# Rescheduling the per-step slots across TensorE, ScalarE and VectorE in the PNA layer kernel, with finer waits for the table look-ups

A Trainium2 kernel in raw Bass, reviewed for correctness before it was run.

## The reference

~~~python
import numpy as np
import jax
import jax.numpy as jnp
def _softmax(x, axis=-1):
    return jax.nn.softmax(x, axis=axis)
def _gelu(x):
    return jax.nn.gelu(x, approximate=True)
def _silu(x):
    return jax.nn.silu(x)
def _sigmoid(x):
    return jax.nn.sigmoid(x)
def _layernorm(x, axis=-1, eps=1e-05):
    m = jnp.mean(x, axis=axis, keepdims=True)
    v = jnp.var(x, axis=axis, keepdims=True)
    return (x - m) / jnp.sqrt(v + eps)
def _scatter_add(tgt, idx, src, axis=0):
    return tgt.at[idx].add(src)
def _segment_sum(src, seg, n):
    return jax.ops.segment_sum(src, seg, n)
kernel_name = 'mk_adj_resnorm_d1_adj_r2_c1aaba'
def setup_inputs(seed: int=0):
    np.random.seed(seed)
    _w = jnp.asarray
    def _rec_inputs():
        import jax
        import jax.numpy as jnp
        _gk = jax.random.key(seed)
        x = -0.003407 + 1.001 * jax.random.normal(jax.random.fold_in(_gk, 1), (32, 256, 64), jnp.float32)
        _a = jax.random.bernoulli(jax.random.fold_in(_gk, 2), 0.0625, (32, 256, 256))
        _a = jnp.logical_or(_a, jnp.swapaxes(_a, -1, -2))
        _a = jnp.logical_or(_a, jnp.eye(256, dtype=bool))
        _af = _a.astype(jnp.float32)
        adj = _af
        return (x, adj)
    x, adj = _rec_inputs()
    def _L0_gnn_setup():
        import jax, jax.numpy as jnp
        import numpy as np
        B, N, DIN, DOUT = (8, 128, 64, 64)
        AVG_D_LOG = 4.86
        EPS = 1e-05
        NEG_BIG = 1000000000.0
        N_AGG, N_SCALE = (4, 3)
        def _pna_forward(x, adj, W_pre, b_pre, W_post, b_post):
            n = adj.shape[1]
            h_i = jnp.broadcast_to(x[:, :, None, :], (x.shape[0], n, n, x.shape[-1]))
            h_j = jnp.broadcast_to(x[:, None, :, :], (x.shape[0], n, n, x.shape[-1]))
            h_cat = jnp.concatenate([h_i, h_j], axis=-1)
            h_mod = jnp.einsum('bnme,ed->bnmd', h_cat, W_pre) + b_pre
            deg = adj.sum(-1)
            deg_safe = jnp.maximum(deg, 1.0)[..., None]
            mask = (adj > 0)[..., None]
            s1 = jnp.einsum('bnm,bnmd->bnd', adj, h_mod)
            mean = s1 / deg_safe
            s2 = jnp.einsum('bnm,bnmd->bnd', adj, h_mod * h_mod)
            var = jax.nn.relu(s2 / deg_safe - mean * mean)
            std = jnp.sqrt(var + EPS)
            mx = jnp.max(jnp.where(mask, h_mod, -NEG_BIG), axis=2)
            mn = jnp.min(jnp.where(mask, h_mod, NEG_BIG), axis=2)
            m = jnp.concatenate([mean, mx, mn, std], axis=-1)
            log_deg = jnp.log(deg + 1.0)[..., None]
            amp = m * (log_deg / AVG_D_LOG)
            att = m * (AVG_D_LOG / jnp.maximum(log_deg, EPS))
            m_all = jnp.concatenate([m, amp, att], axis=-1)
            m_cat = jnp.concatenate([x, m_all], axis=-1)
            return jnp.einsum('bne,ed->bnd', m_cat, W_post) + b_post
        key = jax.random.key(seed)
        k1, k2, k3, k4, k5, k6 = jax.random.split(key, 6)
        inp = jax.random.normal(k1, (B, N, DIN), dtype=jnp.float32)
        adj = jax.random.randint(k2, (B, N, N), 0, 2).astype(jnp.float32)
        W_pre = jax.random.normal(k3, (2 * DIN, DIN), dtype=jnp.float32) / np.sqrt(2 * DIN)
        b_pre = jnp.zeros((DIN,), dtype=jnp.float32)
        post_in = (N_AGG * N_SCALE + 1) * DIN
        W_post = jax.random.normal(k4, (post_in, DOUT), dtype=jnp.float32) / np.sqrt(post_in)
        b_post = jnp.zeros((DOUT,), dtype=jnp.float32)
        return {'input': inp, 'adj': adj, 'W_pre': W_pre, 'b_pre': b_pre, 'W_post': W_post, 'b_post': b_post}
    _L0_gnn_all = _L0_gnn_setup()
    _L0_gnn_in = {k: v for k, v in _L0_gnn_all.items() if k in ('W_pre', 'b_pre', 'W_post', 'b_post')}
    del _L0_gnn_all
    return {'x': x, 'adj': adj, 'L0_gnn_W_pre': _L0_gnn_in['W_pre'], 'L0_gnn_b_pre': _L0_gnn_in['b_pre'], 'L0_gnn_W_post': _L0_gnn_in['W_post'], 'L0_gnn_b_post': _L0_gnn_in['b_post']}
def reference(x, adj, L0_gnn_W_pre, L0_gnn_b_pre, L0_gnn_W_post, L0_gnn_b_post):
    import jax
    import jax.numpy as jnp
    def _L0_gnn_ref(input, adj, W_pre, b_pre, W_post, b_post):
        import jax, jax.numpy as jnp
        import numpy as np
        B, N, DIN, DOUT = (8, 128, 64, 64)
        AVG_D_LOG = 4.86
        EPS = 1e-05
        NEG_BIG = 1000000000.0
        N_AGG, N_SCALE = (4, 3)
        def _pna_forward(x, adj, W_pre, b_pre, W_post, b_post):
            n = adj.shape[1]
            h_i = jnp.broadcast_to(x[:, :, None, :], (x.shape[0], n, n, x.shape[-1]))
            h_j = jnp.broadcast_to(x[:, None, :, :], (x.shape[0], n, n, x.shape[-1]))
            h_cat = jnp.concatenate([h_i, h_j], axis=-1)
            h_mod = jnp.einsum('bnme,ed->bnmd', h_cat, W_pre) + b_pre
            deg = adj.sum(-1)
            deg_safe = jnp.maximum(deg, 1.0)[..., None]
            mask = (adj > 0)[..., None]
            s1 = jnp.einsum('bnm,bnmd->bnd', adj, h_mod)
            mean = s1 / deg_safe
            s2 = jnp.einsum('bnm,bnmd->bnd', adj, h_mod * h_mod)
            var = jax.nn.relu(s2 / deg_safe - mean * mean)
            std = jnp.sqrt(var + EPS)
            mx = jnp.max(jnp.where(mask, h_mod, -NEG_BIG), axis=2)
            mn = jnp.min(jnp.where(mask, h_mod, NEG_BIG), axis=2)
            m = jnp.concatenate([mean, mx, mn, std], axis=-1)
            log_deg = jnp.log(deg + 1.0)[..., None]
            amp = m * (log_deg / AVG_D_LOG)
            att = m * (AVG_D_LOG / jnp.maximum(log_deg, EPS))
            m_all = jnp.concatenate([m, amp, att], axis=-1)
            m_cat = jnp.concatenate([x, m_all], axis=-1)
            return jnp.einsum('bne,ed->bnd', m_cat, W_post) + b_post
        return _pna_forward(input, adj, W_pre, b_pre, W_post, b_post)
    x = _layernorm(x + _L0_gnn_ref(x, adj, L0_gnn_W_pre, L0_gnn_b_pre, L0_gnn_W_post, L0_gnn_b_post), axis=-1)
    return x
_drawn_inputs = setup_inputs
def setup_inputs(seed=0):
    import zlib
    import numpy as np
    out = dict(_drawn_inputs(seed))
    spreads = {'L0_gnn_b_pre': (0.0, 0.1), 'L0_gnn_b_post': (0.0, 0.1)}
    factors = {}
    for name, (base, spread) in spreads.items():
        noise = np.random.default_rng([zlib.crc32(name.encode()), seed]).standard_normal(out[name].shape)
        drawn = base * np.exp(spread * noise) if base else spread * noise
        out[name] = jnp.asarray(drawn.astype(out[name].dtype))
    for name, factor in factors.items():
        out[name] = (out[name] * factor).astype(out[name].dtype)
    return out
~~~

## The kernel before

This version passed the check below.

~~~python
from contextlib import ExitStack
import numpy as np
import concourse.bass as bass
from concourse import mybir
F32 = mybir.dt.float32
F32R = mybir.dt.float32r
BF16 = mybir.dt.bfloat16
ALU = mybir.AluOpType
ACT = mybir.ActivationFunctionType
AX = mybir.AxisListType
P = 128
B, N, D = 32, 256, 64
H = N // P
K = 5
S = 2 ** K
ROWS = 2 * S
TILES = P // ROWS
GH = -(-P // K)
G = H * GH
R = G // TILES
PAD = GH * K
RH = R // H
FILLS = R // 2
TFILLS = -(-R // 4)
J = 3
AVG_D_LOG = 4.86
EPS = 1e-05
EMPTY = -1e9
CH = 4
CHUNKS = B // CH
T_SLOTS = (1, 3, 4, 5, 7, 8, 9)
STATS = 9
STORE_LAG = 6
DEG_SMALL = 4
LOOP_FIRST, UNROLL = 8, 4
LOOP_TRIPS = (B - LOOP_FIRST) // UNROLL
def constants():
    sign = np.zeros((P, RH, TILES, 2, S), np.float32)
    for g in range(GH):
        for i in range(min(K, P - K * g)):
            for s in range(S):
                sign[K * g + i, g // TILES, g % TILES, :, s] = 1.0 if s >> i & 1 else -1.0
    bias = np.array([[1.0 - bin(s % S).count("1")] for s in range(P)], np.float32)
    return np.eye(P, dtype=np.float32), sign.reshape(P, -1), bias
def pna_layer(nc, x, adj, w_pre, b_pre, w_post, b_post, ident_in, sign_in, bias_in, out):
    with ExitStack() as ctx:
        def sb(name, shape, dt=F32):
            return ctx.enter_context(nc.sbuf_tensor(name, shape, dt))
        def sem(name):
            return ctx.enter_context(nc.semaphore(name))
        ident = sb("ident", [P, P])
        sign_f = sb("sign_f", [P, RH, P])
        sign = sb("sign", [P, RH, P], BF16)
        hot_bias = sb("hot_bias", [P, 1])
        w_pq = sb("w_pq", [D + 1, 2 * D])
        w_qq = sb("w_qq", [D, 2 * D])
        w_pT = sb("w_pT", [D, D + 1])
        w_fold = sb("w_fold", [D, 2, J, D])
        w_sum = sb("w_sum", [D, J, D])
        w_x = sb("w_x", [D + 1, J, D])
        w_x0 = sb("w_x0", [D + 1, D])
        w_ms = sb("w_ms", [P, J, D])
        w_mx = sb("w_mx", [P, J, D])
        w_mean = sb("w_mean", [P, 3, J])
        adj_all = sb("adj_all", [P, 2, CH, H, N])
        deg = sb("deg", [P, B * H])
        deg1 = sb("deg1", [P, B * H])
        deg_safe = sb("deg_safe", [P, B * H])
        deg_inv = sb("deg_inv", [P, B * H])
        deg_part = sb("deg_part", [P, B * H])
        scaler = sb("scaler", [P, B * H, 2])
        x_in = [sb(f"x_in{i}", [P, H, D]) for i in range(2)]
        adj_in = [sb(f"adj_in{i}", [P, H, N]) for i in range(2)]
        adjT = [sb(f"adjT{i}", [P, H, N]) for i in range(2)]
        mask = [sb(f"mask{i}", [P, H, N], BF16) for i in range(2)]
        xT = [sb(f"xT{i}", [D + 1, H, PAD]) for i in range(4)]
        pq = [sb(f"pq{i}", [P, H, 3, D]) for i in range(2)]
        table = [sb(f"table{i}", [P, G, S]) for i in range(2)]
        parts = [sb(f"parts{i}", [P, G, 2, S]) for i in range(2)]
        tableT = [sb(f"tableT{i}", [P, R, P], F32R) for i in range(2)]
        hot = [sb(f"hot{i}", [P, R, N], F32R) for i in range(2)]
        acc = [sb(f"acc{i}", [P, 2, 2, N]) for i in range(2)]
        folded = sb("folded", [P, 2, N])
        best = [sb(f"best{i}", [P, N]) for i in range(2)]
        uv = [sb(f"uv{i}", [P, H, 2, D]) for i in range(2)]
        pool_a = sb("pool_a", [P, H, D])
        pool_b = sb("pool_b", [P, H, D])
        pool_c = sb("pool_c", [P, H, D])
        var = [sb(f"var{i}", [P, H, D]) for i in range(2)]
        ms = [sb(f"ms{i}", [P, H, 2, D]) for i in range(2)]
        msT = [sb(f"msT{i}", [P, H, P]) for i in range(4)]
        z = [sb(f"z{i}", [P, H, J, D]) for i in range(2)]
        zs = sb("zs", [P, H, 2, D])
        y1 = sb("y1", [P, H, D])
        y = [sb(f"y_out{i}", [P, H, D]) for i in range(2)]
        y_sq = sb("y_sq", [P, H, D])
        sumsq = sb("sumsq", [P, 2, H])
        root = sb("root", [P, 2, H])
        rstd = sb("rstd", [P, 2, H])
        result = [sb(f"result{i}", [P, H, D]) for i in range(2)]
        eps_col = sb("eps_col", [P, 1])
        ps_main = [ctx.enter_context(nc.psum_tensor(f"ps_main{i}", [P, 2, 2, N], F32)) for i in range(2)]
        ps_hot = [ctx.enter_context(nc.psum_tensor(f"ps_hot{i}", [P, 2, N], F32)) for i in range(2)]
        ps_a = ctx.enter_context(nc.psum_tensor("ps_a", [P, 4 * P], F32))
        ps_b = ctx.enter_context(nc.psum_tensor("ps_b", [P, 4 * P], F32))
        s_const = sem("const_loaded")
        s_x = [sem(f"x_loaded{i}") for i in range(2)]
        s_adj = [sem(f"adj_loaded{i}") for i in range(2)]
        s_all = [sem(f"adj_chunk_loaded{i}") for i in range(2)]
        s_out = [sem(f"stored{i}") for i in range(2)]
        s_fill = sem("fills_done")
        s_setup = sem("setup_step")
        s_setup_pe = sem("setup_pe")
        s_signs = sem("signs_ready")
        s_deg = sem("deg_step")
        s_log = sem("log_ready")
        s_adjT_ps = sem("adjT_in_psum")
        s_xT_ps = sem("xT_in_psum")
        s_q_ps = sem("q_in_psum")
        s_pq_ps = sem("pq_in_psum")
        s_tabT_ps = sem("tableT_in_psum")
        s_hot_ps = sem("hot_in_psum")
        s_sum_ps = sem("sums_in_psum")
        s_msT_ps = sem("msT_in_psum")
        s_z_ps = sem("z_in_psum")
        s_round = sem("round_in_psum")
        s_adjT = sem("adjT_ready")
        s_xT = sem("xT_ready")
        s_p = sem("p_ready")
        s_pq = sem("pq_ready")
        s_tabT = sem("tableT_ready")
        s_hot = sem("hot_ready")
        s_uv = sem("uv_ready")
        s_std = sem("std_ready")
        s_msT = sem("msT_ready")
        s_acc0 = sem("acc_started")
        s_z = sem("z_copied")
        s_sq = sem("sumsq_ready")
        s_root = sem("root_ready")
        s_tab = sem("table_step")
        s_upper = sem("upper_parts_ready")
        s_acc = sem("acc_step")
        s_fold = sem("fold_step")
        s_rstd = sem("rstd_ready")
        s_go_x = sem("go_x_transposes")
        s_go_mask = sem("go_mask")
        s_go_var = sem("go_var")
        s_mask = sem("mask_ready")
        s_lower = sem("lower_parts_ready")
        s_stat = sem("stats_step")
        s_y = sem("y_step")
        s_res = sem("result_ready")
        def wait(eng, s, value):
            if not isinstance(value, int) or value > 0:
                eng.wait_ge(s, value)
        def half(b, c):
            return 8 * b + (16 - 8 * (c % 2))
        def at(s, n):
            return isinstance(s, int) and s == n
        def steps(eng, one_step):
            def has(s):
                return "".join(n for i, n in enumerate("PQMZ") if 0 <= s - i < B)
            for s in range(LOOP_FIRST):
                one_step(s, s % 4, has(s))
            with eng.Fori(0, LOOP_TRIPS) as i:
                for u in range(UNROLL):
                    one_step(UNROLL * i + (LOOP_FIRST + u), u, "PQMZ")
            for s in range(B, B + 3):
                one_step(s, s % 4, has(s))
        x_rows = x.rearrange("b (p t) d -> b p t d", t=H)
        adj_rows = adj.rearrange("b (p t) m -> b p t m", t=H)
        out_rows = out.rearrange("b (p t) d -> b p t d", t=H)
        post = w_post[D:, :].rearrange("(j k d) o -> k d j o", j=J, k=4)
        CONST_LOADS = 15
        FILLED = 13
        SET_UP = 21
        DEG_FIRST = 1 + DEG_SMALL
        DEG_ALL = CHUNKS + 2 * DEG_SMALL
        block = ctx.enter_context(nc.Block())
        @block.sync
        def _(sp):
            def load(b, c):
                wait(sp, s_adjT_ps, b - 1)
                sp.dma_start(adj_in[c % 2][:], adj_rows[b]).then_inc(s_adj[c % 2], 16)
                wait(sp, s_xT_ps, b - 1)
                sp.dma_start(x_in[c % 2][:], x_rows[b]).then_inc(s_x[c % 2], 16)
            loads = [
                (ident[:], ident_in), (sign_f[:].rearrange("p r c -> p (r c)"), sign_in), (hot_bias[:], bias_in),
                (w_pq[0:D, 0:D], w_pre[0:D, :]), (w_pq[D:D + 1, 0:D], b_pre.rearrange("(a d) -> a d", a=1)),
                (w_pq[0:D, D:2 * D], w_pre[D:2 * D, :]), (w_qq[:, 0:D], w_pre[D:2 * D, :]),
                (w_x0[0:D, :], w_post[0:D, :]), (w_x0[D:D + 1, :], b_post.rearrange("(a d) -> a d", a=1)),
                (w_ms[0:D, :, :], post[0]), (w_ms[D:2 * D, :, :], post[3]),
                (w_mx[0:D, :, :], post[1]), (w_mx[D:2 * D, :, :], post[2]),
                (w_fold[:, 0, :, :], post[1]), (w_fold[:, 1, :, :], post[2]),
            ]
            assert len(loads) == CONST_LOADS
            sp.dma_start(*loads[0]).then_inc(s_const, 16)
            load(0, 0)
            for dst, src in loads[1:]:
                sp.dma_start(dst, src).then_inc(s_const, 16)
            load(1, 1)
            for c in range(CHUNKS):
                if c >= 2:
                    sp.wait_ge(s_deg, 1 if c == 2 else 1 + DEG_SMALL + c - 2)
                sp.dma_start(adj_all[:, c % 2], adj_rows[CH * c:CH * c + CH].rearrange("b p t m -> p b t m")) \
                    .then_inc(s_all[c % 2], 16)
                if c in (1, 3):
                    load((c + 3) // 2, (c + 3) // 2)
            def store(b, c):
                wait(sp, s_res, b + 1)
                sp.dma_start(out_rows[b], result[c % 2][:]).then_inc(s_out[c % 2], 16)
            for b in range(UNROLL, 2 * UNROLL):
                load(b, b % 4)
                if b >= STORE_LAG:
                    store(b - STORE_LAG, (b - STORE_LAG) % 4)
            with sp.Fori(0, B // UNROLL - 2) as i:
                for u in range(UNROLL):
                    load(UNROLL * i + (2 * UNROLL + u), u)
                    store(UNROLL * i + (2 * UNROLL + u - STORE_LAG), (u - STORE_LAG) % 4)
            for b in range(B - STORE_LAG, B):
                store(b, b % 4)
            for c in range(2):
                sp.wait_ge(s_out[c], 16 * B // 2)
        @block.tensor
        def _(pe):
            wait(pe, s_const, 16 * CONST_LOADS)
            wait(pe, s_fill, FILLED)
            pe.transpose(ps_b[0:D, 0:D + 1], w_pq[:, 0:D], ident[0:D + 1, 0:D + 1]).then_inc(s_setup_pe, 1)
            pe.wait_ge(s_setup, 2)
            pe.matmul(ps_b[0:D + 1, 0:J * D], w_pT[:], w_sum[:].rearrange("d j o -> d (j o)"), start=True, stop=True) \
                .then_inc(s_setup_pe, 1)
            def adj_transposes(b, c):
                wait(pe, s_adj[c % 2], half(b, c))
                wait(pe, s_pq, b)
                wait(pe, s_tabT, TFILLS * (b - 1))
                for k in range(H):
                    for t in range(H):
                        last = pe.transpose(ps_a[:, (k * H + t) * P:(k * H + t + 1) * P],
                                            adj_in[c % 2][:, t, k::H], ident[:])
                last.then_inc(s_adjT_ps, 1)
            def x_transposes(b, c):
                wait(pe, s_x[c % 2], half(b, c))
                wait(pe, s_adjT, b + 1)
                wait(pe, s_tabT, TFILLS * (b - 1) + 1)
                pe.sem_inc(s_go_x, 1)
                for t in range(H):
                    last = pe.transpose(ps_a[0:D, t * P:(t + 1) * P], x_in[c % 2][:, t, :], ident[:])
                last.then_inc(s_xT_ps, 1)
            def q_rows(b, c):
                wait(pe, s_xT, b + 1)
                wait(pe, s_msT, b - 1)
                wait(pe, s_uv, b)
                wait(pe, s_z, b - 2)
                pe.matmul(ps_b[:, 0:H * PAD], w_qq[:], xT[c % 4][0:D].rearrange("d t m -> d (t m)"),
                          start=True, stop=True).then_inc(s_q_ps, 1)
            def pq_nodes(b, c):
                wait(pe, s_xT, b + 1)
                wait(pe, s_tabT, TFILLS * (b - 1) + 4)
                for t in range(H):
                    last = pe.matmul(ps_a[:, t * P:(t + 1) * P], xT[c % 4][:, t, 0:P], w_pq[:], start=True, stop=True)
                last.then_inc(s_pq_ps, 1)
            def hot_rows(b, c, f):
                wait(pe, s_hot, FILLS * b + f - 1)
                for r in range(2 * f, 2 * f + 2):
                    last = pe.matmul(ps_hot[(c + f) % 2][:, r % 2, :], sign[:, r % RH, :], mask[c % 2][:, r // RH, :],
                                     start=True, stop=True)
                last.then_inc(s_hot_ps, 1)
            def table_transposes(b, c, f, has):
                if f == 0:
                    wait(pe, s_lower, b + 1)
                if "P" in has:
                    if f == 0:
                        wait(pe, s_adjT, b + 2)
                    elif f == 1:
                        wait(pe, s_xT, b + 2)
                    elif f == 4:
                        wait(pe, s_pq, b + 2)
                wait(pe, s_tabT, TFILLS * b + f)
                for r in range(4 * f, min(4 * f + 4, R)):
                    last = pe.transpose(ps_a[:, (r % 4) * P:(r % 4 + 1) * P],
                                        parts[c % 2][:, TILES * r:TILES * r + TILES].rearrange("p g a s -> p (g a s)"),
                                        ident[:])
                last.then_inc(s_tabT_ps, 1)
            def neighbour_sums(b, c):
                wait(pe, s_adjT, b + 1)
                wait(pe, s_pq, b + 1)
                wait(pe, s_msT, b)
                wait(pe, s_tab, K * (b + 1))
                for t in range(H):
                    for k in range(H):
                        last = pe.matmul(ps_b[:, t * P:(t + 1) * P], adjT[c % 2][:, k, t * P:(t + 1) * P],
                                         pq[c % 2][:, k, 1:3, :].rearrange("p a d -> p (a d)"),
                                         start=(k == 0), stop=(k == H - 1))
                last.then_inc(s_sum_ps, 1)
            def look_up(b, c, f):
                if f == 2:
                    wait(pe, s_acc0, b + 1)
                elif f > 2:
                    wait(pe, s_acc, (FILLS - 1) * b + f - 2)
                else:
                    wait(pe, s_acc, (FILLS - 1) * (b - 1) + FILLS - 2 + f)
                if f == 0:
                    wait(pe, s_tabT, TFILLS * (b + 1))
                    wait(pe, s_hot, FILLS * (b + 1))
                for r in range(2 * f, 2 * f + 2):
                    for j in range(TILES):
                        rows = slice(ROWS * j, ROWS * (j + 1))
                        last = pe.matmul(ps_main[(c + f) % 2][:, j, r % 2, :], tableT[c % 2][rows, r, :],
                                         hot[c % 2][rows, r, :], start=True, stop=True)
                last.then_inc(s_round, 1)
            def ms_transposes(b, c, has):
                wait(pe, s_std, b + 1)
                if "P" in has:
                    wait(pe, s_tab, K * (b + 2))
                wait(pe, s_uv, b + 1)
                wait(pe, s_z, b - 1)
                for t in range(H):
                    last = pe.transpose(ps_b[:, t * P:(t + 1) * P], ms[c % 2][:, t].rearrange("p a d -> p (a d)"), ident[:])
                last.then_inc(s_msT_ps, 1)
            def z_nodes(b, c, has):
                wait(pe, s_z, b)
                wait(pe, s_msT, min(b + 2, B) if isinstance(b, int) else b + 2)
                if "Q" in has:
                    wait(pe, s_uv, b + 3)
                wait(pe, s_fold, 2 * (b + 1))
                for t in range(H):
                    zt = ps_b[:, t * J * D:(t + 1) * J * D]
                    pe.matmul(zt, xT[c % 4][:, t, 0:P], w_x[:].rearrange("d j o -> d (j o)"), start=True, stop=False)
                    pe.matmul(zt, msT[c % 4][:, t, :], w_ms[:].rearrange("d j o -> d (j o)"), start=False, stop=False)
                    last = pe.matmul(zt, best[c % 2][:, t * P:(t + 1) * P], w_mx[:].rearrange("d j o -> d (j o)"),
                                     start=False, stop=True)
                last.then_inc(s_z_ps, 1)
            def one_step(s, c, has):
                p, q, m, n = s, s - 1, s - 2, s - 3
                if at(s, 1):
                    pe.wait_ge(s_signs, 1)
                if at(s, 3):
                    pe.wait_ge(s_setup, SET_UP)
                for f in range(FILLS):
                    if "M" in has:
                        look_up(m, c - 2, f)
                    if "P" in has and f == 0:
                        adj_transposes(p, c)
                    if "Q" in has:
                        if f == 0:
                            neighbour_sums(q, c - 1)
                            wait(pe, s_mask, s)
                        hot_rows(q, c - 1, f)
                    if "Z" in has and f == 2:
                        z_nodes(n, c - 3, has)
                    if "P" in has and f == 2:
                        x_transposes(p, c)
                    if "P" in has and f == 4:
                        q_rows(p, c)
                    if "P" in has and f == 6:
                        pq_nodes(p, c)
                    if "Q" in has and f in T_SLOTS:
                        table_transposes(q, c - 1, T_SLOTS.index(f), has)
                    if "Q" in has and f == 11:
                        ms_transposes(q, c - 1, has)
            pe.wait_ge(s_setup, 3)
            steps(pe, one_step)
        @block.scalar
        def _(act):
            def adjT_copy(b, c):
                wait(act, s_adjT_ps, b + 1)
                wait(act, s_sum_ps, b - 1)
                wait(act, s_mask, b - 1)
                nc.scalar.activation(adjT[c % 2][:].rearrange("p k n -> p (k n)"), ps_a[:], ACT.Copy).then_inc(s_adjT, 1)
            def xT_copy(b, c):
                wait(act, s_xT_ps, b + 1)
                wait(act, s_z_ps, b - 3)
                nc.scalar.activation(xT[c % 4][0:D, :, 0:P], ps_a[0:D, 0:H * P].rearrange("p (t m) -> p t m", t=H),
                                     ACT.Copy).then_inc(s_xT, 1)
            def pq_copy(b, c):
                wait(act, s_pq_ps, b + 1)
                wait(act, s_sum_ps, b - 1)
                wait(act, s_stat, STATS * (b - 1))
                src = ps_a[:, 0:H * P].rearrange("p (t a d) -> p t a d", t=H, a=2)
                nc.scalar.activation(pq[c % 2][:, :, 0:2, :], src, ACT.Copy).then_inc(s_p, 1)
                nc.scalar.activation(pq[c % 2][:, :, 2, :], src[:, :, 1, :], ACT.Square).then_inc(s_pq, 1)
            def hot_copy(b, c, f):
                wait(act, s_hot_ps, FILLS * b + f + 1)
                if f == 0:
                    wait(act, s_round, FILLS * (b - 1))
                nc.scalar.activation(hot[c % 2][:, 2 * f:2 * f + 2, :], ps_hot[(c + f) % 2][:], ACT.Relu,
                                     bias=hot_bias[:, 0:1]).then_inc(s_hot, 1)
            def tableT_copy(b, c, f):
                wait(act, s_tabT_ps, TFILLS * b + f + 1)
                n = min(4, R - 4 * f)
                nc.scalar.activation(tableT[c % 2][:, 4 * f:4 * f + n, :],
                                     ps_a[:, 0:n * P].rearrange("p (r m) -> p r m", m=P), ACT.Copy).then_inc(s_tabT, 1)
            def uv_copy(b, c):
                wait(act, s_sum_ps, b + 1)
                wait(act, s_stat, STATS * (b - 1))
                for t in range(H):
                    last = nc.scalar.activation(uv[c % 2][:, t].rearrange("p a d -> p (a d)"), ps_b[:, t * P:(t + 1) * P],
                                                ACT.Copy, scale=deg_inv[:, bass.ds(H * b + t, 1)])
                last.then_inc(s_uv, 1)
            def std_root(b, c):
                wait(act, s_stat, STATS * (b + 1))
                nc.scalar.activation(ms[c % 2][:, :, 1, :], var[c % 2][:], ACT.Sqrt, bias=eps_col[:, 0:1]) \
                    .then_inc(s_std, 1)
            def msT_copy(b, c):
                wait(act, s_msT_ps, b + 1)
                wait(act, s_z_ps, b - 3)
                nc.scalar.activation(msT[c % 4][:].rearrange("p t n -> p (t n)"), ps_b[:, 0:H * P], ACT.Copy) \
                    .then_inc(s_msT, 1)
            def start_acc(b, c):
                wait(act, s_round, FILLS * b + 1)
                wait(act, s_fold, 2 * (b - 1))
                nc.scalar.activation(acc[c % 2][:], ps_main[c % 2][:], ACT.Copy).then_inc(s_acc0, 1)
            def z_copy(b, c):
                wait(act, s_z_ps, b + 1)
                wait(act, s_y, 3 * (b - 1))
                nc.scalar.activation(z[c % 2][:].rearrange("p t j o -> p (t j o)"), ps_b[:, 0:H * J * D], ACT.Copy) \
                    .then_inc(s_z, 1)
            def square_sums(b, c):
                wait(act, s_y, 3 * (b + 1))
                wait(act, s_root, b - 1)
                for t in range(H):
                    nc.scalar.activation(y_sq[:, t, :], y[c % 2][:, t, :], ACT.Square, accum_out=sumsq[:, c % 2, t:t + 1]) \
                        .then_inc(s_sq, 1)
            def norm_root(b, c):
                wait(act, s_sq, H * (b + 1))
                wait(act, s_rstd, b - 1)
                nc.scalar.activation(root[:, c % 2, :], sumsq[:, c % 2, :], ACT.Sqrt, bias=eps_col[:, 0:1],
                                     scale=1.0 / D).then_inc(s_root, 1)
            def logs(first, last, count):
                wait(act, s_deg, count)
                nc.scalar.activation(scaler[:, first:last, 0], deg1[:, first:last], ACT.Ln).then_inc(s_log, 1)
            def one_step(s, c, has):
                p, q, m, n = s, s - 1, s - 2, s - 3
                if at(s, 1):
                    logs(0, H * CH, DEG_FIRST)
                if at(s, 3):
                    logs(H * CH, H * B, DEG_ALL)
                for f in range(FILLS):
                    if "M" in has and f == 0:
                        start_acc(m, c - 2)
                    if "P" in has and f == 0:
                        adjT_copy(p, c)
                    if "Q" in has and f == 0:
                        uv_copy(q, c - 1)
                    if "Q" in has:
                        hot_copy(q, c - 1, f)
                    if "Z" in has and f == 2:
                        z_copy(n, c - 3)
                    if "P" in has and f == 2:
                        xT_copy(p, c)
                    if "P" in has and f == 6:
                        pq_copy(p, c)
                    if "Q" in has and f in T_SLOTS:
                        tableT_copy(q, c - 1, T_SLOTS.index(f))
                    if "Z" in has and f == 6:
                        square_sums(n, c - 3)
                    if "Z" in has and f == 7:
                        norm_root(n, c - 3)
                    if "Q" in has and f == 8:
                        std_root(q, c - 1)
                    if "Q" in has and f == 11:
                        msT_copy(q, c - 1)
            act.wait_ge(s_const, 16 * CONST_LOADS)
            act.wait_ge(s_fill, FILLED)
            nc.scalar.activation(sign[:], sign_f[:], ACT.Copy).then_inc(s_signs, 1)
            steps(act, one_step)
        @block.vector
        def _(dve):
            def table_step(b, c, i):
                if i == 0:
                    wait(dve, s_q_ps, b + 1)
                    wait(dve, s_lower, b - 1)
                wait(dve, s_tab, K * b + i)
                low = table[c % 2][:, :, 0:1 << i]
                node = ps_b[:, 0:H * PAD].rearrange("p (g i) -> p g i", i=K)[:, :, i:i + 1].to_broadcast([P, G, 1 << i])
                nc.vector.tensor_tensor(table[c % 2][:, :, 1 << i:2 << i], low, node, ALU.max).then_inc(s_tab, 1)
            def upper_parts(b, c):
                wait(dve, s_tab, K * (b + 1))
                wait(dve, s_tabT_ps, TFILLS * (b - 1))
                nc.vector.tensor_copy(parts[c % 2][:, :, 0, :].bitcast(F32R), table[c % 2][:]).then_inc(s_upper, 1)
            def take_round(b, c, r):
                wait(dve, s_round, FILLS * b + r + 1)
                if r == 1:
                    wait(dve, s_acc0, b + 1)
                else:
                    wait(dve, s_acc, (FILLS - 1) * b + r - 1)
                a = acc[c % 2][:]
                nc.vector.tensor_tensor(a, ps_main[(c + r) % 2][:], a, ALU.max).then_inc(s_acc, 1)
            def fold(b, c):
                wait(dve, s_acc, (FILLS - 1) * (b + 1))
                wait(dve, s_z_ps, b - 1)
                wait(dve, s_fold, 2 * b)
                a = acc[c % 2]
                nc.vector.tensor_tensor(folded[:], a[:, 0], a[:, 1], ALU.max).then_inc(s_fold, 1)
                wait(dve, s_fold, 2 * b + 1)
                nc.vector.tensor_tensor(best[c % 2][:], folded[:, 0, :], folded[:, 1, :], ALU.max).then_inc(s_fold, 1)
            def norm_inverse(b, c):
                wait(dve, s_root, b + 1)
                wait(dve, s_res, b - 1)
                nc.vector.reciprocal(rstd[:, c % 2, :], root[:, c % 2, :]).then_inc(s_rstd, 1)
            done = [0]
            def degree_chunk(c):
                wait(dve, s_all[c % 2], 16 * (c // 2 + 1))
                nc.vector.tensor_reduce(deg[:, H * CH * c:H * CH * (c + 1)], adj_all[:, c % 2].rearrange("p b t m -> p (b t) m"),
                                        AX.X, ALU.add).then_inc(s_deg, 1)
                done[0] += 1
            def degree_small(a, b):
                for out_, op in ((deg1, lambda: nc.vector.tensor_scalar(deg1[:, a:b], deg[:, a:b], 1.0, None, ALU.add)),
                                 (deg_safe, lambda: nc.vector.tensor_scalar(deg_safe[:, a:b], deg[:, a:b], 1.0, None, ALU.max)),
                                 (deg_inv, lambda: nc.vector.reciprocal(deg_inv[:, a:b], deg_safe[:, a:b])),
                                 (deg_part, lambda: nc.vector.tensor_tensor(deg_part[:, a:b], deg[:, a:b], deg_inv[:, a:b],
                                                                            ALU.mult))):
                    dve.wait_ge(s_deg, done[0])
                    op().then_inc(s_deg, 1)
                    done[0] += 1
            def inverse_logs(a, b, n):
                dve.wait_ge(s_log, 3 * n + 1)
                nc.vector.tensor_scalar(scaler[:, a:b, 1], scaler[:, a:b, 0], EPS, None, ALU.max).then_inc(s_log, 1)
                dve.wait_ge(s_log, 3 * n + 2)
                nc.vector.reciprocal(scaler[:, a:b, 1], scaler[:, a:b, 1]).then_inc(s_log, 1)
            setups = [0]
            def link(ins):
                setups[0] += 1
                ins.then_inc(s_setup, 1)
                dve.wait_ge(s_setup, setups[0])
            def setup_weights():
                dve.wait_ge(s_const, 16 * CONST_LOADS)
                dve.wait_ge(s_fill, FILLED)
                dve.wait_ge(s_setup_pe, 1)
                link(nc.vector.tensor_copy(w_pT[:], ps_b[0:D, 0:D + 1]))
                link(nc.vector.tensor_tensor(w_sum[:], w_fold[:, 0], w_fold[:, 1], ALU.add))
                dve.wait_ge(s_setup_pe, 2)
                link(nc.vector.tensor_copy(w_x[:], ps_b[0:D + 1, 0:J * D].rearrange("d (j o) -> d j o", j=J)))
                link(nc.vector.tensor_tensor(w_x0[0:D, :], w_x0[0:D, :], ident[0:D, 0:D], ALU.add))
                link(nc.vector.tensor_tensor(w_x[:, 0, :], w_x[:, 0, :], w_x0[:], ALU.add))
                link(nc.vector.tensor_scalar(w_mx[D:2 * D], w_mx[D:2 * D], -1.0, None, ALU.mult))
                for i, w in enumerate((w_x, w_ms, w_mx)):
                    k = w.shape[0]
                    link(nc.vector.tensor_scalar(w[:, 1, :], w[:, 1, :], 1.0 / AVG_D_LOG, None, ALU.mult))
                    link(nc.vector.tensor_scalar(w[:, 2, :], w[:, 2, :], AVG_D_LOG, None, ALU.mult))
                    link(nc.vector.tensor_reduce(w_mean[0:k, i, :], w[:], AX.X, ALU.add))
                    link(nc.vector.tensor_scalar(w_mean[0:k, i, :], w_mean[0:k, i, :], 1.0 / D, None, ALU.mult))
                    link(nc.vector.tensor_tensor(w[:], w[:], w_mean[0:k, i, :].unsqueeze(2).to_broadcast([k, J, D]),
                                                 ALU.subtract))
            def one_step(s, c, has):
                p, q, m, n = s, s - 1, s - 2, s - 3
                if at(s, 1):
                    degree_chunk(0)
                    degree_small(0, H * CH)
                    inverse_logs(0, H * CH, 0)
                for r in range(FILLS):
                    if "M" in has and r:
                        take_round(m, c - 2, r)
                    if "P" in has and 5 <= r < 5 + K:
                        table_step(p, c, r - 5)
                    if "P" in has and r == 5 + K:
                        upper_parts(p, c)
                    if "Z" in has and r == 8:
                        norm_inverse(n, c - 3)
                    if at(s, 2) and r % 2 == 0 and 2 <= r:
                        degree_chunk(r // 2)
                        if r // 2 == 6:
                            degree_chunk(7)
                            degree_small(H * CH, H * B)
                    if at(s, 3) and r == 4:
                        inverse_logs(H * CH, H * B, 1)
                if "M" in has:
                    fold(m, c - 2)
            setup_weights()
            steps(dve, one_step)
        @block.gpsimd
        def _(pool):
            fills = [(w_pq[D:D + 1, D:2 * D], 0.0), (eps_col[:], EPS),
                     (table[0][:, :, 0:1], EMPTY), (table[1][:, :, 0:1], EMPTY)]
            for i in range(4):
                fills += [(xT[i][0:D, :, P:PAD], 0.0), (xT[i][D:D + 1], 1.0)]
            for i, (dst, value) in enumerate(fills):
                wait(pool, s_fill, i)
                nc.gpsimd.memset(dst, value).then_inc(s_fill, 1)
            pool.wait_ge(s_fill, len(fills))
            pool.wait_ge(s_const, 16 * CONST_LOADS)
            nc.gpsimd.tensor_scalar(w_qq[:, D:2 * D], w_qq[:, 0:D], -1.0, None, ALU.mult).then_inc(s_fill, 1)
            assert len(fills) + 1 == FILLED
            def neighbours(b, c):
                wait(pool, s_adjT, b + 1)
                wait(pool, s_hot_ps, FILLS * (b - 1))
                pool.sem_inc(s_go_mask, 1)
                nc.gpsimd.tensor_scalar(mask[c % 2][:], adjT[c % 2][:], 0.0, None, ALU.is_gt).then_inc(s_mask, 1)
            def statistics(b, c):
                wait(pool, s_uv, b + 1)
                wait(pool, s_msT_ps, b - 1)
                wait(pool, s_std, b - 1)
                u, v = uv[c % 2][:, :, 0, :], uv[c % 2][:, :, 1, :]
                p, mean = pq[c % 2][:, :, 0, :], ms[c % 2][:, :, 0, :]
                part = deg_part[:, bass.ds(H * b, H)].unsqueeze(2).to_broadcast([P, H, D])
                tensors = ((pool_a[:], p, part, ALU.mult), (mean, pool_a[:], u, ALU.add),
                           (pool_a[:], p, pool_a[:], ALU.subtract), (pool_b[:], mean, u, ALU.add),
                           (pool_b[:], pool_a[:], pool_b[:], ALU.mult), (pool_c[:], u, u, ALU.mult),
                           (pool_c[:], v, pool_c[:], ALU.subtract), (pool_c[:], pool_c[:], pool_b[:], ALU.add))
                for i, (dst, a, b_, op) in enumerate(tensors):
                    wait(pool, s_stat, STATS * b + i)
                    nc.gpsimd.tensor_tensor(dst, a, b_, op).then_inc(s_stat, 1)
                wait(pool, s_stat, STATS * b + len(tensors))
                pool.sem_inc(s_go_var, 1)
                nc.gpsimd.tensor_scalar(var[c % 2][:], pool_c[:], 0.0, None, ALU.max).then_inc(s_stat, 1)
            def lower_parts(b, c):
                wait(pool, s_upper, b + 1)
                wait(pool, s_tabT_ps, TFILLS * (b - 1))
                nc.gpsimd.tensor_tensor(parts[c % 2][:, :, 1, :], table[c % 2][:], parts[c % 2][:, :, 0, :], ALU.subtract) \
                    .then_inc(s_lower, 1)
            def scaled_sum(b, c):
                wait(pool, s_z, b + 1)
                wait(pool, s_y, 3 * b)
                scale = scaler[:, bass.ds(H * b, H), :].unsqueeze(3).to_broadcast([P, H, 2, D])
                nc.gpsimd.tensor_tensor(zs[:], z[c % 2][:, :, 1:3, :], scale, ALU.mult).then_inc(s_y, 1)
                wait(pool, s_y, 3 * b + 1)
                nc.gpsimd.tensor_tensor(y1[:], z[c % 2][:, :, 0, :], zs[:, :, 0, :], ALU.add).then_inc(s_y, 1)
                wait(pool, s_y, 3 * b + 2)
                wait(pool, s_res, b - 1)
                nc.gpsimd.tensor_tensor(y[c % 2][:], y1[:], zs[:, :, 1, :], ALU.add).then_inc(s_y, 1)
            def normalise(b, c):
                wait(pool, s_rstd, b + 1)
                wait(pool, s_out[c % 2], half(b, c) - 16)
                nc.gpsimd.tensor_tensor(result[c % 2][:], y[c % 2][:], rstd[:, c % 2, :].unsqueeze(2).to_broadcast([P, H, D]),
                                        ALU.mult).then_inc(s_res, 1)
            def one_step(s, c, has):
                if "Q" in has:
                    if at(s, 1):
                        pool.wait_ge(s_deg, DEG_FIRST)
                    if at(s, 3):
                        pool.wait_ge(s_deg, DEG_ALL)
                    statistics(s - 1, c - 1)
                if "P" in has:
                    neighbours(s, c)
                if "Z" in has:
                    if at(s, 3):
                        pool.wait_ge(s_log, 6)
                    scaled_sum(s - 3, c - 3)
                    normalise(s - 3, c - 3)
                if "P" in has:
                    lower_parts(s, c)
            steps(pool, one_step)
_INS = ["x", "adj", "L0_gnn_W_pre", "L0_gnn_b_pre", "L0_gnn_W_post", "L0_gnn_b_post"]
def kernel(**inputs):
    import numpy as _np
    import concourse.bacc as _bacc
    from concourse import mybir as _mybir
    from concourse.bass_utils import run_bass_kernel_spmd as _run
    nc = _bacc.Bacc("TRN2", target_bir_lowering=False, num_devices=1)
    arrays, args = {}, []
    given = [(name, inputs[name]) for name in _INS] + list(zip(("ident", "sign", "bias"), constants()))
    for name, a in given:
        a = _np.ascontiguousarray(a)
        arrays[f"in_{name}_dram"] = a
        args.append(nc.dram_tensor(f"in_{name}_dram", a.shape, _mybir.dt.from_np(a.dtype), kind="ExternalInput").ap())
    args.append(nc.dram_tensor("out_0_dram", (B, N, D), F32, kind="ExternalOutput").ap())
    pna_layer(nc, *args)
    r = _run(nc, [arrays], core_ids=[0])
    return r.results[0]["out_0_dram"]
~~~

## The change

The change redistributes work over the 13 slots of each pipeline step. Adjacency and x transposes, table transposes and normalisation work all move to later slots, and the output product is split over two slots. The look-up no longer waits in slot 0 for a whole batch of `hot` and `tableT`; each slot waits only for the rows it reads. The waits guarding `ps_a` are rewritten for its new order of users, so that TensorE stalls less at the start of a step.

~~~diff
--- before.py
+++ after.py
@@ -27,9 +27,9 @@
 EPS = 1e-05
 EMPTY = -1e9
 CH = 4
 CHUNKS = B // CH
-T_SLOTS = (1, 3, 4, 5, 7, 8, 9)
+T_SLOTS = (4, 6, 7, 8, 9, 10, 11)
 STATS = 9
 STORE_LAG = 6
 DEG_SMALL = 4
 LOOP_FIRST, UNROLL = 8, 4
@@ -240,9 +240,8 @@
                 last.then_inc(s_adjT_ps, 1)
             def x_transposes(b, c):
                 wait(pe, s_x[c % 2], half(b, c))
                 wait(pe, s_adjT, b + 1)
-                wait(pe, s_tabT, TFILLS * (b - 1) + 1)
                 pe.sem_inc(s_go_x, 1)
                 for t in range(H):
                     last = pe.transpose(ps_a[0:D, t * P:(t + 1) * P], x_in[c % 2][:, t, :], ident[:])
                 last.then_inc(s_xT_ps, 1)
@@ -254,9 +253,9 @@
                 pe.matmul(ps_b[:, 0:H * PAD], w_qq[:], xT[c % 4][0:D].rearrange("d t m -> d (t m)"),
                           start=True, stop=True).then_inc(s_q_ps, 1)
             def pq_nodes(b, c):
                 wait(pe, s_xT, b + 1)
-                wait(pe, s_tabT, TFILLS * (b - 1) + 4)
+                wait(pe, s_tabT, TFILLS * (b - 1) + 1)
                 for t in range(H):
                     last = pe.matmul(ps_a[:, t * P:(t + 1) * P], xT[c % 4][:, t, 0:P], w_pq[:], start=True, stop=True)
                 last.then_inc(s_pq_ps, 1)
             def hot_rows(b, c, f):
@@ -269,12 +268,10 @@
                 if f == 0:
                     wait(pe, s_lower, b + 1)
                 if "P" in has:
                     if f == 0:
-                        wait(pe, s_adjT, b + 2)
+                        wait(pe, s_xT, b + 2)
                     elif f == 1:
-                        wait(pe, s_xT, b + 2)
-                    elif f == 4:
                         wait(pe, s_pq, b + 2)
                 wait(pe, s_tabT, TFILLS * b + f)
                 for r in range(4 * f, min(4 * f + 4, R)):
                     last = pe.transpose(ps_a[:, (r % 4) * P:(r % 4 + 1) * P],
@@ -298,11 +295,11 @@
                 elif f > 2:
                     wait(pe, s_acc, (FILLS - 1) * b + f - 2)
                 else:
                     wait(pe, s_acc, (FILLS - 1) * (b - 1) + FILLS - 2 + f)
-                if f == 0:
-                    wait(pe, s_tabT, TFILLS * (b + 1))
-                    wait(pe, s_hot, FILLS * (b + 1))
+                wait(pe, s_hot, FILLS * b + f + 1)
+                if f % 2 == 0:
+                    wait(pe, s_tabT, TFILLS * b + f // 2 + 1)
                 for r in range(2 * f, 2 * f + 2):
                     for j in range(TILES):
                         rows = slice(ROWS * j, ROWS * (j + 1))
                         last = pe.matmul(ps_main[(c + f) % 2][:, j, r % 2, :], tableT[c % 2][rows, r, :],
@@ -316,21 +313,22 @@
                 wait(pe, s_z, b - 1)
                 for t in range(H):
                     last = pe.transpose(ps_b[:, t * P:(t + 1) * P], ms[c % 2][:, t].rearrange("p a d -> p (a d)"), ident[:])
                 last.then_inc(s_msT_ps, 1)
-            def z_nodes(b, c, has):
-                wait(pe, s_z, b)
-                wait(pe, s_msT, min(b + 2, B) if isinstance(b, int) else b + 2)
-                if "Q" in has:
-                    wait(pe, s_uv, b + 3)
-                wait(pe, s_fold, 2 * (b + 1))
-                for t in range(H):
-                    zt = ps_b[:, t * J * D:(t + 1) * J * D]
-                    pe.matmul(zt, xT[c % 4][:, t, 0:P], w_x[:].rearrange("d j o -> d (j o)"), start=True, stop=False)
-                    pe.matmul(zt, msT[c % 4][:, t, :], w_ms[:].rearrange("d j o -> d (j o)"), start=False, stop=False)
-                    last = pe.matmul(zt, best[c % 2][:, t * P:(t + 1) * P], w_mx[:].rearrange("d j o -> d (j o)"),
-                                     start=False, stop=True)
-                last.then_inc(s_z_ps, 1)
+            def z_nodes(b, c, t, has):
+                if t == 0:
+                    wait(pe, s_z, b)
+                    wait(pe, s_msT, min(b + 2, B) if isinstance(b, int) else b + 2)
+                    if "Q" in has:
+                        wait(pe, s_uv, b + 3)
+                    wait(pe, s_fold, 2 * (b + 1))
+                zt = ps_b[:, t * J * D:(t + 1) * J * D]
+                pe.matmul(zt, xT[c % 4][:, t, 0:P], w_x[:].rearrange("d j o -> d (j o)"), start=True, stop=False)
+                pe.matmul(zt, msT[c % 4][:, t, :], w_ms[:].rearrange("d j o -> d (j o)"), start=False, stop=False)
+                last = pe.matmul(zt, best[c % 2][:, t * P:(t + 1) * P], w_mx[:].rearrange("d j o -> d (j o)"),
+                                 start=False, stop=True)
+                if t == H - 1:
+                    last.then_inc(s_z_ps, 1)
             def one_step(s, c, has):
                 p, q, m, n = s, s - 1, s - 2, s - 3
                 if at(s, 1):
                     pe.wait_ge(s_signs, 1)
@@ -338,26 +336,25 @@
                     pe.wait_ge(s_setup, SET_UP)
                 for f in range(FILLS):
                     if "M" in has:
                         look_up(m, c - 2, f)
-                    if "P" in has and f == 0:
-                        adj_transposes(p, c)
                     if "Q" in has:
                         if f == 0:
                             neighbour_sums(q, c - 1)
                             wait(pe, s_mask, s)
                         hot_rows(q, c - 1, f)
-                    if "Z" in has and f == 2:
-                        z_nodes(n, c - 3, has)
-                    if "P" in has and f == 2:
+                    if "P" in has and f == 1:
+                        adj_transposes(p, c)
+                    if "Z" in has and f in (2, 3):
+                        z_nodes(n, c - 3, f - 2, has)
+                    if "P" in has and f == 3:
                         x_transposes(p, c)
-                    if "P" in has and f == 4:
+                    if "P" in has and f == 5:
+                        pq_nodes(p, c)
                         q_rows(p, c)
-                    if "P" in has and f == 6:
-                        pq_nodes(p, c)
                     if "Q" in has and f in T_SLOTS:
                         table_transposes(q, c - 1, T_SLOTS.index(f), has)
-                    if "Q" in has and f == 11:
+                    if "Q" in has and f == 12:
                         ms_transposes(q, c - 1, has)
             pe.wait_ge(s_setup, 3)
             steps(pe, one_step)
         @block.scalar
@@ -437,29 +434,29 @@
                     logs(H * CH, H * B, DEG_ALL)
                 for f in range(FILLS):
                     if "M" in has and f == 0:
                         start_acc(m, c - 2)
-                    if "P" in has and f == 0:
-                        adjT_copy(p, c)
                     if "Q" in has and f == 0:
                         uv_copy(q, c - 1)
                     if "Q" in has:
                         hot_copy(q, c - 1, f)
-                    if "Z" in has and f == 2:
+                    if "P" in has and f == 1:
+                        adjT_copy(p, c)
+                    if "Z" in has and f == 3:
                         z_copy(n, c - 3)
-                    if "P" in has and f == 2:
+                    if "P" in has and f == 3:
                         xT_copy(p, c)
-                    if "P" in has and f == 6:
+                    if "P" in has and f == 5:
                         pq_copy(p, c)
                     if "Q" in has and f in T_SLOTS:
                         tableT_copy(q, c - 1, T_SLOTS.index(f))
-                    if "Z" in has and f == 6:
+                    if "Q" in has and f == 7:
+                        std_root(q, c - 1)
+                    if "Z" in has and f == 9:
                         square_sums(n, c - 3)
-                    if "Z" in has and f == 7:
+                    if "Z" in has and f == 10:
                         norm_root(n, c - 3)
-                    if "Q" in has and f == 8:
-                        std_root(q, c - 1)
-                    if "Q" in has and f == 11:
+                    if "Q" in has and f == 12:
                         msT_copy(q, c - 1)
             act.wait_ge(s_const, 16 * CONST_LOADS)
             act.wait_ge(s_fill, FILLED)
             nc.scalar.activation(sign[:], sign_f[:], ACT.Copy).then_inc(s_signs, 1)
@@ -550,13 +547,13 @@
                     inverse_logs(0, H * CH, 0)
                 for r in range(FILLS):
                     if "M" in has and r:
                         take_round(m, c - 2, r)
-                    if "P" in has and 5 <= r < 5 + K:
-                        table_step(p, c, r - 5)
-                    if "P" in has and r == 5 + K:
+                    if "P" in has and 6 <= r < 6 + K:
+                        table_step(p, c, r - 6)
+                    if "P" in has and r == 6 + K:
                         upper_parts(p, c)
-                    if "Z" in has and r == 8:
+                    if "Z" in has and r == 11:
                         norm_inverse(n, c - 3)
                     if at(s, 2) and r % 2 == 0 and 2 <= r:
                         degree_chunk(r // 2)
                         if r // 2 == 6:
~~~

## The check

The check is the build for the chip, then a run in the instruction-level simulator with its race detector on. The run must end, and the outputs must be finite and agree with the reference within bounds. The ways it can end:

A. it passes
B. a data race: two accesses to the same memory (SBUF, PSUM or DRAM) that nothing orders, a PSUM bank conflict among them
C. a semaphore race: a wait that different increments can meet, or an increment or clear that is not ordered with a wait and can change what the wait sees
D. deadlock or hang: instructions wait on each other for ever, whether the build finds the cycle, the simulator stops, or the run times out
E. NaN or inf turns up in an output or on the way
F. wrong values: finite, but they differ from the reference by more than the check allows
G. a read of memory that was never written or still holds another tile's data, or an access out of bounds
H. the build refuses the kernel: no space, an operand or instruction that the hardware rules do not allow, or a check of the builder such as low-precision accumulation
I. the chip stops the program with an error

## The review, before the run

The riskiest place is `ps_a`, whose order of users changed. In step s TensorE now writes adjT(s) in slot 1, xT(s) in 3, table fill 0 of s-1 in 4, pq(s) in 5, and fills 1..6 of s-1 in 6..11.

- adjT(s) follows fill 6 of s-2. It waits `s_tabT` for 7(s-1), exactly that fill's count.
- xT(s) follows adjT(s). `wait(pe, s_adjT, b + 1)` covers it, so the dropped `s_tabT` wait was not needed.
- Fill 0 of s-1 follows xT(s). It waits `s_xT` for b+2 = s+1.
- pq(s) follows fill 0. It waits `TFILLS * (b - 1) + 1`.
- Fill 1 follows pq(s), with `s_pq` b+2. Later fills chain through `TFILLS * b + f`.
- In step 32 there is no P. Fill 0 then waits 7·31, the last fill of batch 30, which is the true previous user.

`ps_b` keeps its order: sums(s-1), z(s-3), q(s), msT(s-1).

- z waits `s_uv` = s and `s_msT` = s-1.
- `q_rows` waits `s_z` = s-2 and `s_uv` = s.
- `ms_transposes` waits `s_tab` = 5(s+1) and `s_z` = s-2.
- The next sums wait `s_msT` and `s_tab`.
- Splitting z puts only `ps_main` and `ps_hot` writes between its halves. The second `start=True` clears bits of a finished group, not data. The increment sits on the last matmul of t=1, so `z_copy` and the reuse of `best`, `xT` and `msT` still see both halves done.

Finer look-up waits: slot f reads rows 2f and 2f+1.

- `hot` copy f gives count 13b+f+1.
- Table fill (2f)//4 = f//2 gives 7b+f//2+1. Odd f shares the fill of f-1, and f=12 needs 7b+7.
- No later TensorE write relied on the old bulk wait. `hot_rows` has its own `FILLS * b + f - 1`, the adjT transposes have their `s_tabT` wait, and `ps_main` uses `s_acc`/`s_acc0`.

Buffer reuse on the other engines is unchanged.

- `hot_copy` slot 0 waits `s_round` = 13(b-1). This also frees `tableT`, which is copied later on the same engine.
- `adjT` waits `s_sum_ps` and `s_mask`.
- `pq` waits `s_sum_ps` and `s_stat`.
- `parts` waits `s_tabT_ps` = 7(b-1).

Deadlock was checked slot by slot.

- ScalarE order 1 adjT, 3 z then xT, 4 fill 0, 5 pq, 6..11 fills matches TensorE order. `hot_rows` f needs only copy f-2.
- VectorE `table_step` at r=6 needs `q_rows` from slot 5. That precedes look-up 6, and TensorE needs only round f-2 back, so they do not block each other.
- `norm_inverse` at r=11 needs `norm_root` in slot 10. That needs `square_sums` in 9 and GpSimd's `scaled_sum`, which comes after `statistics` and `neighbours` and depends only on slots 0 to 3, except in step 3, where it also needs VectorE's `inverse_logs` at r=4.
- GpSimd then stalls in `normalise` until r=11. Everything waiting on `lower_parts(s)` is in step s+1 slot 4 or later. `upper_parts` precedes `norm_inverse` at r=11.
- `std_root` in slot 7 feeds `ms_transposes` in slot 12.
- The degree chunks in step 2 and their SP loads need only earlier rounds. load(2) is issued before chunk 2.

Edges:

- Step 0 has P only, and its waits on counts not above zero are skipped.
- Steps 33 and 34 run z with `min(b + 2, B)` and no `s_uv` wait.
- Slots up to 12 and r up to 11 fit in FILLS = 13, and `T_SLOTS` has 7 entries for TFILLS = 7.

Semaphores: no new increments appear and none are lost; `s_z_ps` still rises once per batch. In the `Fori` body the new wait values are linear in the loop variable, like those already there.

Shapes, dtypes, operands and arithmetic are untouched, so build rules, uninitialised reads and numerics stay as in the passing version.

Least trust: the `ps_a` hand-off among xT, fill 0, pq and fill 1, where an off-by-one count would be a race. The counts came out exact.

A 93%, B 3%, C 0.5%, D 2%, E 0.3%, F 0.5%, G 0.2%, H 0.4%, I 0.1%
Forecast: A.

## The result

The version passed the check.

## Which parts matter

Each of these was run through the same check:

- the change without its part at lines 31 to 244 (from `T_SLOTS = (1, 3, 4, 5, 7, 8, 9)`) of the kernel before: deadlocked ("DeadlockException: Deadlock detected! / simulate(): machine quiescent with 34 timeline(s) still parked — deadlock: /   core 0 I-272: parked on DeviceAcquire { device: Engine { engine: PE, component: WAIT_STAGE }, role: OTHER, parts: DeviceParts { mask: 65535, mode: 0 } }")
- the change without its part at lines 258 to 276 (from `wait(pe, s_tabT, TFILLS * (b - 1) + 4)`) of the kernel before: failed with a data race ("PsumBankConflict: PSUM bank conflict (core 0): Activation READ(ps_a) and the earlier PE WRITE(ps_a) both use PSUM bank 6, partitions 0-31, and nothing orders them: the earlier instruction is PE instruction #35 and engine Activation is only synchronized with PE instructions through #29. Two engines may not access one 2048-byte PSUM bank within the same 32-partition quadrant at the same time, reads included and whether or not their bytes overlap (here partitions 0-127 on PE and 0-63 on Activation): the bank is one single-ported RAM per partition and the ha")

## Why

The risky place is `ps_a`, a single PSUM bank that TensorE fills and ScalarE empties. In step s the change sets TensorE's order of writers: adjT(s) in slot 1, xT(s) in slot 3, fill 0 of batch s-1 in slot 4, pq(s) in slot 5, then fills 1 to 6 in slots 6 to 11. Each writer must wait for the ScalarE copy of the writer just before it.

- adjT(s) waits `s_tabT` for 7(s-1), the last fill of batch s-2.
- xT(s) waits `wait(pe, s_adjT, b + 1)`.
- Fill 0 waits `wait(pe, s_xT, b + 2)`, which is s+1.
- pq(s) waits `wait(pe, s_tabT, TFILLS * (b - 1) + 1)`, the copy of fill 0.
- Fill 1 waits `wait(pe, s_pq, b + 2)`. Later fills chain on `TFILLS * b + f`.

Two left-out runs show that the slots and these waits belong together.

The run without lines 31 to 244 keeps `T_SLOTS = (1, 3, 4, 5, 7, 8, 9)` and the old x wait, but has the new fill waits. In step 1, TensorE reaches fill 0 of batch 0 in slot 1. There it waits for `s_xT` to reach 2. That increment comes from ScalarE's `xT_copy(1)`, which needs `x_transposes(1)`. TensorE issues those in slot 3, after the waiter, so it waits on its own later work. The deadlock message fits: it names the PE wait stage.

By reading, either half of that part alone would also stall. With the new `T_SLOTS` and the old x wait, `x_transposes(1)` in slot 3 would want `s_tabT` at 1, but fill 0 comes in slot 4. Dropping that wait was therefore required. This half alone was not run.

The run without lines 258 to 276 keeps the old fill waits in the new slots. Fill 0 then waits for `s_adjT` in place of `s_xT`, and its `s_lower` and `s_tabT` waits do not cover `xT_copy` of this step, so its transposes can overwrite `ps_a` before `xT_copy` has read it.

The tool's numbers fit a count of TensorE transposes and matmuls from 1:

- Setup is 1–2. Step 0 is 3–11 (adjacency 4, x 2, pq 2, q 1).
- Step 1: sums 12–15, slot 0 hot rows 16–17, slot 1 hot rows 18–19, adjacency 20–23, hot rows 24–27 for slots 2 and 3, x transposes 28–29, slot 4 hot rows 30–31, fill 0 32–35.

ScalarE is synchronized through #29, the x transpose that raises `s_xT_ps`. The conflicting write is #35, the last of fill 0. The partitions agree too: 0-63 for the xT read, 0-127 for the fill. That version also keeps pq's wait for 7(b-1)+4, which slot 5 could never meet in step 1; the race was reported first.

The finer look-up waits hold by arithmetic. Slot f reads rows 2f and 2f+1, which `hot` copy f writes (count 13b+f+1). Fill f//2 writes rows 4(f//2) onward, so `TFILLS * b + f // 2 + 1` covers them, and slot 12 needs fill 6, count 7b+7. On its own, a wait without the `+ 1` would not cover the fill an even slot reads. Other TensorE waits overlap with it here: fill 6 of batch b waits for `TFILLS * b + 6` in the step before, which covers fills 0 to 5. Leaving the `+ 1` out was not run.

The split output product keeps one increment, on the last matmul of t = 1, and nothing writes `ps_b` between the halves. Raising `s_z_ps` after t = 0 would let `z_copy` start while t = 1 was still to be written; not run.

The pass covers the whole schedule. The left-out runs test only the `ps_a` slots and waits. No run isolates the look-up waits, the split product or the later slots for `norm_root`, `square_sums` and `norm_inverse`, and no timing is shown.

## On a chip

Nothing shown was run on a chip. The split output product relies on the second `start=True` clearing accumulate bits but not data in the shared bank; the Trainium skill's page on PSUM reports this as measured on trn2. Whether the new slots save time is left open, since no timing is shown.

## The review in hindsight

The review was right, and the deciding step was listing the users of `ps_a` in the new TensorE order and matching each wait to the copy just before it. Its statement that fill 0 "waits `s_xT` for b+2 = s+1" names the very ordering whose absence gave the bank conflict in the second left-out run. Its place of least trust, "the `ps_a` hand-off among xT, fill 0, pq and fill 1", is where both left-out runs failed.

One remark is weaker than the facts. On the dropped `s_tabT` wait in `x_transposes` it says the wait "was not needed". With the new `T_SLOTS` it could not have been met: in step 1 it asks for fill 0's copy from slot 3, while TensorE issues fill 0 in slot 4. This did not affect the forecast.

The deadlock part compared ScalarE's order with TensorE's and followed the VectorE and GpSimd chains by slot. The look-up counts, 13b+f+1 and 7b+f//2+1, were worked out rather than assumed.

## What to carry to other kernels

When several users share one PSUM bank and their order moves, write out the new order and check that each writer waits for the last read of what the writer just before it wrote. A wait that does not match the order can fail in two ways: it lets a write overtake a reader (the bank conflict above), or it asks for work that the same engine issues later (the deadlock above). Move slots and waits together, and check both against the engine's program order, starting with the first step in which two batches overlap.
